# A change to a kernel

A Trainium2 kernel in raw Bass. Each change is traced through the code before it is run; then its result is given, and at the end why.

## The inputs

From the reference program:

~~~python
kernel_name = 'mk_decoder_postln_d2_seqx_r4_792e1f'
~~~

The reference program's inputs, by name, type and shape:

~~~text
x: float32 [8, 256, 256]
ctx_768: float32 [8, 256, 192]
L0_attn_W_qkv: float32 [256, 768]
L0_attn_b_qkv: float32 [768]
L0_attn_W_vconv: float32 [256, 3]
L0_xattn_Wv: float32 [128, 256]
L0_xattn_bv: float32 [128]
L0_xattn_Wt: float32 [128, 192]
L0_xattn_bt: float32 [128]
L0_ffn_w1_w: float32 [1024, 256]
L0_ffn_w1_s: float32 [1024]
L0_ffn_w2_w: float32 [1024, 256]
L0_ffn_w2_s: float32 [1024]
L0_ffn_h1_w: float32 [1024, 1024]
L0_ffn_h1_s: float32 [1024]
L0_ffn_h2_w: float32 [1024, 1024]
L0_ffn_h2_s: float32 [1024]
L0_ffn_w3_w: float32 [256, 1024]
L0_ffn_w3_s: float32 [256]
L1_attn_Wqkv: float32 [768, 256]
L1_attn_bqkv: float32 [768]
L1_attn_Wout: float32 [256, 256]
L1_attn_bout: float32 [256]
L1_attn_proj: float32 [16, 16, 64]
L1_xattn_Wq: float32 [256, 256]
L1_xattn_bq: float32 [256]
L1_xattn_Wk: float32 [192, 256]
L1_xattn_bk: float32 [256]
L1_xattn_Wv: float32 [192, 256]
L1_xattn_bv: float32 [256]
L1_xattn_Wo: float32 [256, 256]
L1_xattn_bo: float32 [256]
L1_ffn_gate_w: float32 [256, 8]
L1_ffn_w1: float32 [8, 256, 1024]
L1_ffn_b1: float32 [8, 1024]
L1_ffn_w2: float32 [8, 1024, 256]
L1_ffn_b2: float32 [8, 256]
~~~

## The kernel

This version passes the check below. Parts that the changes do not touch are left out, as marked.

~~~python
from contextlib import ExitStack
import numpy as np
import concourse.bass as bass
from concourse import mybir
F32 = mybir.dt.float32
F32R = mybir.dt.float32r
U32 = mybir.dt.uint32
ALU = mybir.AluOpType
ACT = mybir.ActivationFunctionType
AX = mybir.AxisListType
P = 128
B, S, D = 8, 256, 256
DC = 192
TT = S // P
NT = B * TT
KC = D // P
CK = DC // 2
HID = 1024
FC = HID // P
NH, DH, M = 16, 16, 64
NE = 8
SB = 512
NSB = B * S // SB
BPS = SB // S
EPS_LN = 1e-5
DELTA = 1e-6
CLAMP = 10000.0
MASKED = -2.0 ** 126
CW = 1024
TOPK = 2
BT = 256
XPB = B * S // BT
NBK = (TOPK * B * S - NE) // BT + NE
NONE = 1 << 20
PAIRS = NH // 2
QUADS = NH // 4
NPIECE = 2 * KC + 2 * FC + 2
BR = BT // P
PAIR = 2
NQ = FC // PAIR
AHEAD = 3
GATED_BANKS = ((6,), (7,), (5,), (0,), (1,), (3,))
GATED_EARLY = len(GATED_BANKS)
C_BANKS = (2, 4, 6, 7, 5, 0, 1, 3)
W1C, W2C = KC * HID + FC, FC * D + D
def f(ap):
    return ap.bitcast(F32)
class Line:
    def __init__(self, e, own):
        self.e, self.own, self.n, self.met = e, own, 0, {}
    def wait_ge(self, sem, value):
        if value > self.met.get(id(sem), 0):
            self.e.wait_ge(sem, value)
            self.met[id(sem)] = value
    def mark(self, made):
        made.then_inc(self.own, 1)
        self.n += 1
    def wait_own(self):
        self.wait_ge(self.own, self.n)
class Use:
    def __init__(self, bank, filled, full, drained, turn):
        self.ap, self.filled, self.full, self.drained, self.turn = bank, filled, full, drained, turn
        self.done = turn + 1
def in_rounds(items):
    order = []
    for n, (first, prio, name, args, at) in enumerate(items):
        for step, r in enumerate(range(at) if isinstance(at, int) else at):
            order.append((first + r, prio if isinstance(prio, int) else prio[step], first, n, name, step, args))
    return [x[4:] for x in sorted(order)]
def ab_steps():
    items = [(0, 0, "X", (0,), 1), (5, 0, "RC", (), 1), (0, 0, "WQ", (), 1)]
    items += [(max(0, b - 2), 0, "X", (b,), 1) for b in range(1, B)]
    items += [(4, 0, "P0", (), 1)]
    items += [(1 + b, 1, "A", (b,), 6) for b in range(B)]
    items += [(2, 0, "WB", (), 1)]
    items += [(6 + b, 0, "B", (b,), 7) for b in range(B)]
    items.append((9, 8, "P1", (), 1))
    items += [(min(16 + g, 18), 8, "G", divmod(g, 2), 1) for g in range(GATED_EARLY)]
    return in_rounds(items)
# ... lines 80 to 94 left out
def f_steps():
    return in_rounds([(NQ * j + q, 0, "BLK", (j, q), 5 if q == NQ - 1 else 4) for j in range(NBK) for q in range(NQ)])
def g_steps():
    return in_rounds([(b, 0, "SUM", (b,), 3) for b in range(B)])
AB, DE, FS, GS = ab_steps(), de_steps(), f_steps(), g_steps()
def bank_order():
    every, low, held, upper, wide = range(8), range(6), range(6, 8), range(4, 8), range(8, 10)
# ... lines 102 to 104 left out
    for name, step, args in AB:
# ... lines 106 to 117 left out
    for name, step, args in DE:
# ... lines 119 to 122 left out
        elif name == "QUAD" and step == 0:
            out.append((("D", "f", *args), wide))
        elif name == "QUAD" and step < 3:
            out.append((("D", "s", *args, step - 1), wide))
        elif name == "QUAD":
            out.append((("D", "a", *args), upper))
        elif name in ("DDR", "EDR"):
            out.append(((name[0], "t", *args), upper))
        elif name == "EPRE" and step:
            out.append((("E", "kqv"[step - 1], *args), upper))
        elif name == "PAIR" and step == 0:
            out.append((("E", "s", *args), wide))
        elif name == "PAIR" and step == 1:
            out += [(("E", "p", *args, i), upper) for i in range(2)]
        elif name == "PAIR" and args[1] % 2:
            out.append((("E", "a", args[0], args[1] // 2), upper))
        elif name in ("DFIN", "EFIN"):
            key = {0: "c", 1: "o", 3: "x", 5: "l", 7: "r"}.get(step)
            out += [((name[0], key, *args), upper)] if key else []
    out += [(("F", "n"), low), (("F", "i"), low), (("F", "x", 0), low)]
    for name, step, (j, q) in FS:
        if step == 0 and q == NQ - 2 and j + 1 < NBK:
            out.append((("F", "x", j + 1), low))
        if step == 0:
            out.append((("F", "h", j, q), low))
        elif step == 3 and q == 0:
            out.append((("F", "y", j), held))
    return out
def build(nc, a, out):
    ctx, mid, early, late = ExitStack(), ExitStack(), ExitStack(), ExitStack()
    first_pieces, dw_scope, part, fpart, cpart = (ExitStack() for _ in range(5))
    with ctx:
        def sem(name):
            return ctx.enter_context(nc.semaphore(name))
        def sb(name, shape, dt=F32, scope=ctx, side="left"):
            return scope.enter_context(nc.sbuf_tensor(name, shape, dt, side=side))
        def hilo(name, shape, scope, side="left"):
            return [sb(f"{name}_{n}", shape, F32R, scope, side) for n in ("hi", "lo")]
        def ring(n, make):
            return [make(i) for i in range(n)]
        psum = ctx.enter_context(nc.psum_tensor("bank", [P, 8 * 512], F32))
        banks = [psum[:, i * 512:(i + 1) * 512] for i in range(8)] + [psum[:, i * 1024:(i + 1) * 1024] for i in range(2)]
        filled, drained = [sem(f"filled{i}") for i in range(10)], [sem(f"drained{i}") for i in range(10)]
        fills, turns, nth, use, turns_before = [0] * 10, [0] * 10, {}, {}, {}
        for key, group in bank_order():
            stage = key[0]
            if stage in "DF" and stage not in turns_before:
                turns_before[stage] = list(turns)
            i = group[nth.get(group, 0) % len(group)]
            nth[group] = nth.get(group, 0) + 1
            fills[i] += key[:2] != ("F", "y")
            use[key] = Use(banks[i], filled[i], fills[i], drained[i], turns[i])
            turns[i] += 1
        own = {n: sem(f"own_{n}") for n in ("pe", "act", "dve", "pool")}
        x_tok = sb("x_tok", [P, NT, D])
        ident = sb("ident", [P, P])
# ... lines 179 to 181 left out
        shares = sb("shares", [P, NT, TOPK])
        before = sb("before", [P, P], F32R)
# ... lines 184 to 191 left out
        s_var, s_pow, s_scale, s_x, s_xhi = ({k: sem(f"ln{k}_{n}") for k in "ABCDE" if n != "xhi" or k != "E"}
                                             for n in ("var", "pow", "scale", "x", "xhi"))
# ... lines 194 to 201 left out
        x_rows = nc.dram_tensor("x_rows", (B * S, D), F32, kind="Internal").ap()
        y_rows = nc.dram_tensor("y_rows", (TOPK * B * S, D), F32, kind="Internal").ap()
        split_qk = ring(2, lambda i: nc.dram_tensor(f"split_qk{i}", (2, 2, 4, 4 * DH, KC * S), F32, kind="Internal").ap())
        slot_codes = nc.dram_tensor("slot_codes", (NE * B * S + BT, 1), U32, kind="Internal").ap()
        def xt(b):
            return [(xt_hi[:, k, b * S:(b + 1) * S], xt_lo[:, k, b * S:(b + 1) * S]) for k in range(KC)]
        def staged(i, source):
            n = int(np.prod(source.shape[1:]))
            return staging[i][0:source.shape[0], 0:n].rearrange("p (a b) -> p a b", a=source.shape[1])
# ... lines 211 to 215 left out
        wraw = ring(3, lambda i: sb(f"wraw{i}", [P, CW], F32, first_pieces, "right"))
# ... lines 217 to 246 left out
        def third(w, k):
            n = "qkv".index(k) * D
            return w[:, :, n:n + D]
        dw = hilo("dw", [P, KC, 3 * D], dw_scope)
        hid = ring(2, lambda i: hilo(f"hid{i}", [P, FC, SB], late, "right"))
        sg = ring(2, lambda i: sb(f"sg{i}", [P, SB], F32, late, "right"))
# ... lines 253 to 257 left out
        sbp = lambda name, shape, dt=F32: sb(name, shape, dt, part, "right")
# ... lines 259 to 288 left out
        dw_scope.close()
        mid.close()
        scale_e = float(DH) ** -0.5
        lim = CLAMP / scale_e
        l_db, l_eb = sem("l_db"), sem("l_eb")
        s_dwo, s_ew = sem("dwo"), sem("ew")
        s_xb, s_cthi = {k: sem(f"xb_{k}") for k in "DE"}, {k: sem(f"ct_hi_{k}") for k in "DE"}
        s_vone, s_prob = sem("ones"), sem("e_prob")
        s_qkhi, s_qklo, w_qk, l_qk = sem("e_qkhi"), sem("e_qklo"), ring(2, lambda i: sem(f"w_qk{i}")), ring(2, lambda i: sem(f"l_qk{i}"))
        s_rm, s_re, s_rf, s_rb, s_rs, s_sh = (sem(f"r_{n}") for n in ("m", "e", "f", "b", "s", "sh"))
        s_seen, s_slot = sem("r_seen"), sem("r_slot")
        w_rows, w_codes = ring(2, lambda i: sem(f"w_rows{i}")), ring(2, lambda i: sem(f"w_codes{i}"))
        sbf = lambda name, shape, dt=F32: sb(name, shape, dt, fpart, "right")
        w1raw, w2raw = ring(4, lambda i: sbf(f"w1raw{i}", [P, W1C])), ring(4, lambda i: sbf(f"w2raw{i}", [P, W2C]))
        w1 = ring(4, lambda i: hilo(f"w1{i}", [P, KC, PAIR * P], fpart, "right"))
        w2 = ring(6, lambda i: hilo(f"w2{i}", [P, PAIR, D], fpart, "right"))
        xg = ring(4, lambda i: sbf(f"xg{i}", [P, BR, D]))
        xgt = ring(2, lambda i: hilo(f"xgT{i}", [P, KC, BT], fpart, "right"))
        gh = ring(4, lambda i: hilo(f"gh{i}", [P, PAIR, BT], fpart, "right"))
        ysb = ring(3, lambda i: sbf(f"yblock{i}", [P, BR, D]))
        counts, ends, past = sbf("counts", [P, NE]), sbf("ends", [P, NE]), sbf("past", [P, NE])
        expert_of, row_stats, row_i = sbf("expert_of", [P, NBK]), sbf("row_stats", [P, 4]), sbf("row_i", [P, 1], U32)
        wrow_i = sbf("wrow_i", [P, NBK], U32)
        block_codes, block_codes_f = sbf("block_codes", [NBK, BT], U32), sbf("block_codes_f", [NBK, BT])
        code_f, token_f = sbf("code_f", [P, BR * NBK]), sbf("token_f", [P, BR * NBK])
        slot_i, token_i = sbf("slot_i", [P, BR * NBK], U32), sbf("token_i", [P, BR * NBK], U32)
        fpart.close()
        ycs = [sb(f"yc{b}", [P, TOPK, TT, D], F32, cpart, "right") for b in range(B)]
        cpart.close()
        l_w1, l_w2 = ring(4, lambda i: sem(f"l_w1{i}")), ring(4, lambda i: sem(f"l_w2{i}"))
        l_xg, l_bc = ring(4, lambda i: sem(f"l_xg{i}")), sem("l_bc")
        w_y = ring(3, lambda i: sem(f"w_y{i}"))
        l_yc = ring(B, lambda i: sem(f"l_yc{i}"))
        s_frow, s_fw, s_codes, s_slots, s_tok = (sem(f"f_{n}") for n in ("row", "w", "codes", "slots", "tok"))
        s_xghi, s_w1hi, s_w2hi, s_w1lo, s_w2lo, s_w2lp = (sem(f"f_{n}") for n in ("xghi", "w1hi", "w2hi", "w1lo", "w2lo", "w2lp"))
        s_gh, s_y = sem("f_gh"), sem("f_y")
        w_out = sem("w_out")
        def product(pe, o, pairs, start=True, stop=True):
            n = len(pairs)
            for i, ((sh, sl), (mh, ml)) in enumerate(pairs):
                pe.e.matmul(o, sl, mh, start=start and i == 0, stop=False)
                pe.e.matmul(o, sh, ml, start=False, stop=False)
                made = pe.e.matmul(o, sh, mh, start=False, stop=stop and i == n - 1)
            return made
        def transposes(pe, parts):
            for dst, src in parts:
                n = src.shape[0]
                made = pe.e.transpose(dst, src, ident[0:n, 0:n])
            return made
        def quarters(ap, tile):
            return [(ap[:, c * S + t * P:c * S + (t + 1) * P], tile[:, t, c * P:(c + 1) * P]) for c in range(KC) for t in range(TT)]
        def ln_stats(dve, fam, b, r):
            stats, mv, rstd = ln[fam][b % 2]
            dve.wait_own()
            for t in range(TT):
                made = dve.e.bn_stats(stats[:, t, :], r[:, t, :])
            dve.mark(made)
            dve.wait_own()
            dve.wait_ge(s_x[fam], b - 1)
            for t in range(TT):
                made = dve.e.bn_aggr(mv[:, t, :], stats[:, t, :])
            dve.mark(made)
            dve.wait_own()
            dve.e.tensor_scalar(rstd[:, :], mv[:, :, 1], EPS_LN, None, ALU.add).then_inc(s_var[fam], 1)
        def ln_pow(pool, fam, b):
            _, _, rstd = ln[fam][b % 2]
            pool.wait_ge(s_const, 1)
            pool.wait_ge(s_var[fam], b + 1)
            pool.e.tensor_tensor(rstd[:, :], rstd[:, :], minus_half[:, 0:TT], ALU.pow).then_inc(s_pow[fam], 1)
        def ln_scale(dve, fam, b):
            _, mv, rstd = ln[fam][b % 2]
            dve.wait_ge(s_pow[fam], b + 1)
            dve.e.scalar_tensor_tensor(out=mv[:, :, 0], in0=mv[:, :, 0], scalar=-1.0, in1=rstd[:, :], op0=ALU.mult,
                                       op1=ALU.mult).then_inc(s_scale[fam], 1)
        def ln_apply(act, fam, k, r):
            _, mv, rstd = ln[fam][k % 2]
            b = k % B
            act.wait_ge(s_scale[fam], k + 1)
            for t in range(TT):
                made = act.e.activation(x_tok[:, b * TT + t, :], r[:, t, :], ACT.Identity, scale=rstd[:, t:t + 1],
                                        bias=mv[:, t, 0:1])
            made.then_inc(s_x[fam], 1)
        def ln_pe(pe, fam, b):
            u = use[fam, "x", b]
            pe.wait_ge(l_ident, 32)
            pe.wait_ge(s_x[fam], b + 1)
            pe.wait_ge(u.drained, u.turn)
            transposes(pe, quarters(u.ap, x_tok[:, b * TT:(b + 1) * TT, :])).then_inc(u.filled, 1)
        def ln_hi(act, fam, b, hi):
            u = use[fam, "x", b]
            act.wait_ge(u.filled, u.full)
            act.e.activation(hi, u.ap[:, :].rearrange("p (c t) -> p c t", c=KC), ACT.Identity).then_inc(s_xhi[fam], 1)
        def ln_lo(dve, fam, b, hi, lo):
            u = use[fam, "x", b]
            dve.wait_ge(s_xhi[fam], b + 1)
            dve.e.tensor_tensor(lo, u.ap[:, :].rearrange("p (c t) -> p c t", c=KC), f(hi), ALU.subtract).then_inc(u.drained, 1)
        def xt_part(x, b):
            return x[:, :, b * S:(b + 1) * S]
        def wait_x(line, b):
            line.wait_ge(*((s_xdve, b + 1) if b < 2 else (s_xpool, b - 1)))
        def wait_xt(line, stage, b):
            u = use[stage, "x", b]
            line.wait_ge(u.drained, u.done)
        def stored(line, b, which):
            line.wait_ge(w_qk[which], 16 * 8 * b)
        def piece_done(m):
            s, n = divmod(m, NPIECE)
            if n < 4:
                return use["C", "g", s, 2 * n + 1, 1]
            return use["C", "h", s, (n - 4) // FC, (n - 4) % FC] if n < NPIECE - 2 else use["C", "y", s * BPS + BPS - 1]
        def one_hot(line, b):
            r = rt[b % 2]
            oh, idf = r[:, :, 3:5, :], r[:, :, 6, :]
            line.wait_ge(l_rt, 16 * 5)
            line.wait_ge(s_rf, b + 1)
            for t in range(TT):
                for j in range(TOPK):
                    made = line.e.tensor_scalar(oh[:, t, j, :], iota8[:, :], idf[:, t, j:j + 1], None, ALU.is_equal)
            line.mark(made)
            line.wait_own()
            line.e.tensor_tensor(both[b % 2][:, :, :], oh[:, :, 0, :], oh[:, :, 1, :], ALU.add).then_inc(s_rb, 1)
        def set_shares(line, b):
            r = rt[b % 2]
            line.wait_ge(s_rs, b + 1)
            for t in range(TT):
                made = line.e.tensor_scalar(shares[:, b * TT + t, :], r[:, t, 2, 0:TOPK], r[:, t, 5, 3:4], 1.0, ALU.mult, ALU.mult)
            made.then_inc(s_sh, 1)
        def add_seen(line, b):
            u = use["E", "r", b]
            line.wait_ge(u.filled, u.full)
            line.wait_ge(s_seen, b)
            line.wait_ge(s_rb, b + 1)
            line.mark(line.e.tensor_tensor(seen[:, :], f(seen[:, :]), f(both[b % 2][:, 0, :]), ALU.add))
            line.wait_own()
            line.e.tensor_tensor(seen[:, :], f(seen[:, :]), f(both[b % 2][:, 1, :]), ALU.add).then_inc(s_seen, 1)
        def w1_cols(j, q):
            return w1raw[j % 4][:, 0:KC * HID].rearrange("p (k n) -> p k n", k=KC)[:, :, q * PAIR * P:(q + 1) * PAIR * P]
        def w2_cols(j, q):
            return w2raw[j % 4][:, q * PAIR * D:(q + 1) * PAIR * D].rearrange("p (k n) -> p k n", k=PAIR)
        def pool_program(pool):
            def split(pair, raw, done):
                pool.mark(pool.e.tensor_scalar(pair[0], raw, 1.0, 0.0, ALU.mult, ALU.add))
                pool.wait_own()
                pool.e.tensor_tensor(pair[1], raw, f(pair[0]), ALU.subtract).then_inc(done, 1)
            def piece(m):
                pool.wait_ge(l_piece[m % 3], 16 * (m // 3 + 1))
                if m >= 3:
                    old = piece_done(m - 3)
                    pool.wait_ge(old.filled, old.full)
                split([w[:, :] for w in wpiece[m % 3]], wraw[m % 3][:, :], s_piece)
            def context(n):
                pool.wait_ge(l_ctx[n % 2], 16 * (n // 2 + 1))
                if n >= 2:
                    old = use["B", "v", n - 2] if n < B + 2 else use["E", "v", n - 2 - B]
                    pool.wait_ge(old.filled, old.full)
                split([c[:, :, :] for c in ctx_t[n % 2]], ctx_raw[n % 2 if n < B else 0], s_ctx)
# ... lines 445 to 448 left out
            for name, step, args in AB:
# ... lines 450 to 463 left out
                elif name == "A":
                    b, = args
                    if step == 0:
# ... lines 467 to 472 left out
                        for c in range(KC):
                            pool.e.tensor_scalar(uT[b % 2][:, c, :], vpad[b % 2][:, c, 2:S + 2], wconv[:, c, 2:3], 1.0,
                                                 ALU.mult, ALU.mult).then_inc(s_u, 1)
                    elif step == 3:
                        ln_pow(pool, "A", b)
# ... lines 478 to 497 left out
            def add_bias(stage, b, bo, l_bo, n_bo):
                before_it = "C" if stage == "D" else "D"
                old = use[before_it, "x", b]
                pool.wait_ge(l_bo, n_bo)
                pool.wait_ge(s_x[before_it], b + 1)
                pool.wait_ge(old.filled, old.full)
                for t in range(TT):
                    x = x_tok[:, b * TT + t, :]
                    made = pool.e.tensor_tensor(x, x, bo[:, :], ALU.add)
                made.then_inc(s_xb[stage], 1)
# ... lines 508 to 560 left out
            def gather(dst, rows, index, done):
                pool.e.indirect_dma_start(dst, None, rows, bass.IndirectOffsetOnAxis(ap=index, axis=0)).then_inc(done, 16)
            def gather_weights(j):
                pool.wait_ge(s_fw, 1)
                if j >= 4:
                    old = use["F", "h", j - 4, NQ - 1]
                    pool.wait_ge(old.drained, old.done)
                gather(w1raw[j % 4][:, :], a["F_w1"], wrow_i[:, j:j + 1], l_w1[j % 4])
                if j >= 4:
                    old = use["F", "y", j - 4]
                    pool.wait_ge(old.drained, old.done)
                gather(w2raw[j % 4][:, :], a["F_w2"], wrow_i[:, j:j + 1], l_w2[j % 4])
            def gather_x(j):
                pool.wait_ge(s_tok, 1)
                for i in range(2):
                    pool.wait_ge(w_rows[i], 16 * B // 2)
                if j >= 4:
                    old = use["F", "x", j - 4]
                    pool.wait_ge(old.filled, old.full)
                for t in range(BR):
                    gather(xg[j % 4][:, t, :], x_rows, token_i[:, t * NBK + j:t * NBK + j + 1], l_xg[j % 4])
            def split_w(n):
                pool.wait_ge(s_w2hi, n + 1)
                pool.e.tensor_tensor(w2[n % 6][1][:, 1, :], w2_cols(*divmod(n, NQ))[:, 1, :], f(w2[n % 6][0][:, 1, :]),
                                     ALU.subtract).then_inc(s_w2lp, 1)
            pool.wait_ge(s_frow, 1)
            for i in range(2):
# ... lines 588 to 596 left out
            for name, step, (j, q) in FS:
# ... lines 598 to 604 left out
                elif step == 4:
# ... lines 606 to 608 left out
                    for t in range(BR):
                        pool.e.indirect_dma_start(
                            y_rows, bass.IndirectOffsetOnAxis(ap=slot_i[:, t * NBK + j:t * NBK + j + 1], axis=0),
                            ysb[j % 3][:, t, :], None, bounds_check=TOPK * B * S - 1, oob_is_err=False).then_inc(w_y[j % 3], 16)
            for name, step, (b,) in GS:
                if step == 0:
                    ln_pow(pool, "C", B + b)
        def sync_program(sp):
            def load(dst, src, done):
                sp.e.dma_start(dst, src).then_inc(done, 16)
            def piece(m):
                if m >= 3:
                    sp.wait_ge(s_piece, m - 2)
                load(wraw[m % 3][:, :], a["C_w"][m % NPIECE], l_piece[m % 3])
            for name, step, args in AB:
                if name == "X":
                    b, = args
                    if b >= 2:
                        sp.wait_ge(*((s_xdve, b - 1) if b < 4 else (s_xpool, b - 3)))
                    load(xraw[b % 2][:, :, :], a["xT"][:, :, b * S:(b + 1) * S], l_xt[b % 2])
                    if b == 0:
# ... lines 630 to 704 left out
            for name, step, args in DE:
# ... lines 706 to 711 left out
                elif name == "EFIN" and step == 4:
                    sp.wait_ge(s_x["E"], b + 1)
                    load(x_rows[b * S:(b + 1) * S, :].rearrange("(t p) d -> p t d", p=P), x_tok[:, b * TT:(b + 1) * TT, :], w_rows[b % 2])
            for i in range(3):
# ... lines 716 to 728 left out
        def tensor_program(pe):
            def gated(s, o, mat):
                u, m = use["C", "g", s, o, mat], s * NPIECE + o // 2
                wh, wl = wpiece[m % 3]
                cols = slice(s * SB, (s + 1) * SB)
                terms = []
                for k in range(KC):
                    c0 = ((mat * 2 + o % 2) * KC + k) * P
                    terms.append(((wh[:, c0:c0 + P], wl[:, c0:c0 + P]), (xt_hi[:, k, cols], xt_lo[:, k, cols])))
                pe.wait_ge(s_piece, m + 1)
                pe.wait_ge(u.drained, u.turn)
                product(pe, u.ap[:, :], terms).then_inc(u.filled, 1)
# ... lines 741 to 881 left out
            def drain_heads(stage, b, c):
                u, last = use[stage, "t", b, c], use[stage, "a", b, 2 * c + 1]
                pe.wait_ge(last.drained, last.done)
                pe.wait_ge(u.drained, u.turn)
                into = u.ap[:, :].rearrange("p (t q h) -> p t q h", t=TT, q=2)
                transposes(pe, [(into[:, t, q], acc[stage][:, q, t * P:(t + 1) * P]) for t in range(TT) for q in range(2)]).then_inc(u.filled, 1)
# ... lines 888 to 1067 left out
            pe.wait_ge(u.drained, u.turn)
            pe.e.matmul(u.ap[:, 0:NE], ones_r[:, :], seen[:, :], start=True, stop=True).then_inc(u.filled, 1)
            u = use["F", "i"]
            pe.wait_ge(s_codes, 1)
            pe.wait_ge(u.drained, u.turn)
            transposes(pe, [(u.ap[:, t * NBK:(t + 1) * NBK], block_codes_f[:, t * P:(t + 1) * P]) for t in range(BR)]).then_inc(u.filled, 1)
            def block_x(j):
                u = use["F", "x", j]
                pe.wait_ge(l_xg[j % 4], 16 * BR * (j // 4 + 1))
                pe.wait_ge(u.drained, u.turn)
                transposes(pe, [(u.ap[:, c * BT + t * P:c * BT + (t + 1) * P], xg[j % 4][:, t, c * P:(c + 1) * P])
                                for c in range(KC) for t in range(BR)]).then_inc(u.filled, 1)
            block_x(0)
            for name, step, (j, q) in FS:
                n = j * NQ + q
                if step == 0:
                    if q == NQ - 2 and j + 1 < NBK:
                        block_x(j + 1)
                    (h1, l1), (xh, xl) = w1[n % 4], xgt[j % 2]
                    u, ux = use["F", "h", j, q], use["F", "x", j]
                    pe.wait_ge(ux.drained, ux.done)
                    pe.wait_ge(s_w1lo, n + 1)
                    pe.wait_ge(u.drained, u.turn)
                    for i in range(PAIR):
                        fcols = slice(i * P, (i + 1) * P)
                        made = product(pe, u.ap[:, i * BT:(i + 1) * BT],
                                       [((h1[:, k, fcols], l1[:, k, fcols]), (xh[:, k, :], xl[:, k, :])) for k in range(KC)])
                    made.then_inc(u.filled, 1)
                elif step == 3:
                    (gh_h, gh_l), (h2, l2) = gh[n % 4], w2[n % 6]
                    u, hidden = use["F", "y", j], use["F", "h", j, q]
                    if q == 0:
                        pe.wait_ge(u.drained, u.turn)
                    pe.wait_ge(hidden.drained, hidden.done)
                    pe.wait_ge(s_w2lo, n + 1)
                    pe.wait_ge(s_w2lp, n + 1)
                    for i in range(PAIR):
                        fc = q * PAIR + i
                        for t in range(BR):
                            st = slice(t * P, (t + 1) * P)
                            for k, (hh, ww) in enumerate(((gh_l, h2), (gh_h, l2), (gh_h, h2))):
                                made = pe.e.matmul(u.ap[:, t * D:(t + 1) * D], hh[:, i, st], ww[:, i, :],
                                                   start=fc == 0 and k == 0 and t == 0, stop=fc == FC - 1 and k == 2,
                                                   skip_group_check=True)
                    made.then_inc(s_y, 1)
        def scalar_program(act):
            act.wait_ge(s_const, 1)
            act.e.activation(small_a[0][:, 8:12], minus_half[:, :], ACT.Exp)
            for name, step, args in AB:
                if name == "A":
                    b, = args
                    ub = {k: use["A", k, b] for k in "qkvscupo"}
                    if step == 0:
                        act.wait_ge(l_ab, 32)
                        for k in "vqk":
                            u, which = ub[k], "qkv".index(k)
                            act.wait_ge(u.filled, u.full)
                            if b < 2:
                                act.wait_ge(s_vz, 2)
                            elif k == "v":
                                act.wait_ge(s_conv, b - 1)
                            else:
                                old = use["A", "s", b - 2]
                                act.wait_ge(old.filled, old.full)
                            for c in range(KC):
                                dst = vpad[b % 2][:, c, 1:S + 1] if k == "v" else (qa if k == "q" else ka)[b % 2][:, c, :]
                                made = act.e.activation(dst, u.ap[:, c * S:(c + 1) * S], ACT.Identity,
                                                        bias=bqkv[:, which * KC + c:which * KC + c + 1])
                            made.then_inc(u.drained, 1)
                    elif step == 1:
                        u, pr, small = ub["s"], prob_a[b % 2], small_a[b % 3]
                        nmx, den = small[:, 2:4], small[:, 4:6]
                        act.wait_ge(s_nm, b + 1)
# ... lines 1141 to 1150 left out
                        act.e.activation(ctok[b % 2][:, :, :], ub["c"].ap[:, :].rearrange("p (t d) -> p t d", t=TT),
                                         ACT.Identity).then_inc(ub["c"].drained, 1)
                        act.wait_ge(ub["u"].filled, ub["u"].full)
                        act.e.activation(utok[b % 2][:, :, :], ub["u"].ap[:, :].rearrange("p (t d) -> p t d", t=TT),
                                         ACT.Identity).then_inc(ub["u"].drained, 1)
                    elif step == 2:
                        u = ub["p"]
                        act.wait_ge(u.filled, u.full)
                        if b >= 2:
                            old = use["A", "o", b - 2]
                            act.wait_ge(old.filled, old.full)
                        act.e.activation(probt_a[b % 2][:, :], u.ap[:, 0:3 * P], ACT.Identity).then_inc(s_phi, 1)
                    elif step == 4:
                        ln_apply(act, "A", b, resid[b % 2])
# ... lines 1165 to 1204 left out
            for s in range(NSB):
                act.wait_ge(l_ffn, 32)
                for n in range(4):
                    for b in range((s - 1) * BPS, s * BPS) if s and n == 2 else ():
                        ln_apply(act, "C", b, resid[b % 3])
                    for oo in range(2):
# ... lines 1211 to 1213 left out
                        if o >= 2 or s:
                            old = use["C", "g", *divmod(s * FC + o - 2, FC), 1]
                            act.wait_ge(old.drained, old.done)
                        act.e.activation(sg[o % 2][:, :], u.ap[:, :], ACT.Silu, scale=scl[:, 0, o:o + 1]).then_inc(u.drained, 1)
                for layer in range(2):
                    for o in range(FC):
                        u = use["C", "h", s, layer, o]
                        act.wait_ge(u.filled, u.full)
                        act.e.activation(u.ap[:, :], u.ap[:, :], ACT.Gelu, scale=scl[:, 2 + layer, o:o + 1]).then_inc(s_hid, 1)
            act.wait_ge(s_piece, NSB * NPIECE)
            ln_hi(act, "C", 0, xd[0][:, :, :])
            def keep_sums(stage, b, i):
                u = use[stage, "a", b, i]
                act.wait_ge(u.filled, u.full)
                if b or i >= 2:
                    old = use[stage, "t", *divmod(b * KC + i // 2 - 1, KC)]
                    act.wait_ge(old.filled, old.full)
                act.e.activation(acc[stage][:, i % 2, :], u.ap[:, 0:S], ACT.Identity).then_inc(u.drained, 1)
            def finish(stage, step, b):
                if step == 0:
                    u = use[stage, "c", b]
                    act.wait_ge(u.filled, u.full)
                    if b:
                        old = use[stage, "o", b - 1]
                        act.wait_ge(old.filled, old.full)
                    act.e.activation(cT2[stage][0][:, :, :], u.ap[:, :].rearrange("p (c s) -> p c s", c=KC),
                                     ACT.Identity).then_inc(s_cthi[stage], 1)
                elif step == 2:
                    ln_apply(act, stage, b, resid[b % 2 if stage == "D" else 2])
            for name, step, args in DE:
# ... lines 1244 to 1294 left out
                elif name == "PAIR" and step == 1:
# ... lines 1296 to 1301 left out
                    for i in range(2):
                        u = use["E", "p", b, p, i]
                        act.wait_ge(u.filled, u.full)
                        act.e.activation(prob_e[n % 3][:, i, :, :], u.ap[:, :].rearrange("p (k s) -> p k s", k=TT), ACT.Exp,
                                         scale=scale_e).then_inc(u.drained, 1)
                elif name == "PAIR" and step == 2 and args[1] % 2:
                    b, p = args
                    keep_sums("E", b, p // 2)
                elif name == "EFIN":
                    b, = args
                    finish("E", step, b)
                    if step == 3:
                        u = use["E", "x", b]
                        act.wait_ge(u.filled, u.full)
                        if b:
                            old = use["E", "l", b - 1]
                            act.wait_ge(old.filled, old.full)
                        act.e.activation(xtf[:, :, :], u.ap[:, :].rearrange("p (c t) -> p c t", c=KC), ACT.Identity).then_inc(u.drained, 1)
                    elif step == 5:
                        r = rt[b % 2]
                        act.wait_ge(s_rm, b + 1)
                        for t in range(TT):
                            made = act.e.activation(r[:, t, 1, :], r[:, t, 0, :], ACT.Exp, bias=r[:, t, 5, 0:1],
                                                    accum_out=r[:, t, 5, 1:2])
                        made.then_inc(s_re, 1)
            def split_w(n):
                j, q = divmod(n, NQ)
                act.wait_ge(l_w1[j % 4], 16 * (j // 4 + 1))
                if n >= 4:
                    old = use["F", "h", *divmod(n - 4, NQ)]
                    act.wait_ge(old.filled, old.full)
                act.e.activation(w1[n % 4][0][:, :, :], w1_cols(j, q), ACT.Identity).then_inc(s_w1hi, 1)
                act.wait_ge(l_w2[j % 4], 16 * (j // 4 + 1))
                act.wait_ge(s_y, n - 5)
                act.e.activation(w2[n % 6][0][:, :, :], w2_cols(j, q), ACT.Identity).then_inc(s_w2hi, 1)
            def block_x(j):
                u = use["F", "x", j]
                act.wait_ge(u.filled, u.full)
                if j >= 2:
                    old = use["F", "h", j - 2, NQ - 1]
                    act.wait_ge(old.filled, old.full)
                act.e.activation(xgt[j % 2][0][:, :, :], u.ap[:, :].rearrange("p (c t) -> p c t", c=KC), ACT.Identity).then_inc(s_xghi, 1)
            for n in range(AHEAD):
                if n == AHEAD - 1:
                    block_x(0)
                split_w(n)
            for name, step, (j, q) in FS:
                n = j * NQ + q
                if step == 0:
                    if n + AHEAD < NBK * NQ:
                        split_w(n + AHEAD)
                    if q == NQ - 2 and j + 1 < NBK:
                        block_x(j + 1)
                    u = use["F", "h", j, q]
                    act.wait_ge(u.filled, u.full)
                    for i in range(PAIR):
                        c, cols = KC * HID + q * PAIR + i, slice(i * BT, (i + 1) * BT)
                        made = act.e.activation(u.ap[:, cols], u.ap[:, cols], ACT.Gelu, bias=w1raw[j % 4][:, c:c + 1])
                    made.then_inc(s_gh, 1)
            for name, step, (b,) in GS:
                if step == 2:
                    ln_apply(act, "C", B + b, x_tok[:, b * TT:(b + 1) * TT, :])
        def vector_program(dve):
            def x_split(b):
                raw = xraw[b % 2]
                hi, lo = (x[:, :, b * S:(b + 1) * S] for x in (xt_hi, xt_lo))
                dve.wait_ge(l_xt[b % 2], 16 * (b // 2 + 1))
                dve.mark(dve.e.tensor_copy(hi, raw[:, :, :]))
                dve.wait_own()
                dve.e.tensor_tensor(lo, raw[:, :, :], f(hi), ALU.subtract).then_inc(s_xdve, 1)
            def w_split(pair, raw, done):
                dve.mark(dve.e.tensor_copy(pair[0], raw))
                dve.wait_own()
                dve.e.tensor_tensor(pair[1], raw, f(pair[0]), ALU.subtract).then_inc(done, 1)
            for name, step, args in AB:
                if name == "X" and args[0] < 2:
                    x_split(*args)
                elif name == "WQ":
                    for n, k in enumerate("vqk"):
                        dve.wait_ge(l_wqkv[n], 16)
                        w_split([third(w, k) for w in wqkv], third(staged(0, a["A_wqkv"]), k), s_wqkv)
                elif name == "RC":
                    dve.wait_ge(l_stage[1], 32)
                    dve.e.tensor_copy(before[:, :], staging[1][:, 0:P]).then_inc(s_before, 1)
                elif name == "A":
                    b, = args
                    ub = {k: use["A", k, b] for k in "qkvscupo"}
                    small = small_a[b % 3]
                    mx, nmx, den, rin = (small[:, 2 * j:2 * j + 2] for j in range(4))
# ... lines 1391 to 1403 left out
                    elif step == 1:
# ... lines 1405 to 1408 left out
                        dve.wait_own()
                        dve.e.tensor_scalar(nmx, mx, -scale_a, None, ALU.mult).then_inc(s_nm, 1)
                    elif step == 2:
                        u = ub["p"]
# ... lines 1413 to 1417 left out
                        dve.e.scalar_tensor_tensor(out=ndiag_a[b % 2][:, :, :], in0=u.ap[:, :].rearrange("p (t k) -> p t k", t=TT)[:, :, 0:P],
                                                   scalar=-1.0, in1=ident[:, None, :].to_broadcast([P, TT, P]), op0=ALU.mult,
                                                   op1=ALU.mult).then_inc(u.drained, 1)
                        dve.wait_ge(ub["s"].drained, ub["s"].done)
                        dve.mark(dve.e.reciprocal(rin, den))
                    elif step == 3:
# ... lines 1424 to 1426 left out
                        dve.wait_ge(l_x[b % 2], 16 * (b // 2 + 1))
                        dve.wait_ge(s_x["A"], b - 1)
                        for t in range(TT):
                            made = dve.e.scalar_tensor_tensor(out=r[:, t, :], in0=u.ap[:, t * D:(t + 1) * D], scalar=rin[:, t:t + 1],
# ... lines 1431 to 1438 left out
                elif name == "B":
# ... lines 1440 to 1445 left out
                    elif step == 4:
# ... lines 1447 to 1449 left out
                        dve.e.scalar_tensor_tensor(out=recb[:, :, :], in0=recb[:, :, :], scalar=1e8,
                                                   in1=ud.ap[:, :].rearrange("p (t s) -> p t s", t=TT), op0=ALU.min,
                                                   op1=ALU.mult).then_inc(ud.drained, 1)
                        dve.wait_ge(ud.drained, ud.done)
                        dve.wait_ge(s_x["A"], b + 1)
                        dve.wait_ge(s_x["B"], b)
                        dve.mark(dve.e.tensor_tensor(r[:, :, :], recb[:, :, :], x_tok[:, b * TT:(b + 1) * TT, :], ALU.add))
                        ln_stats(dve, "B", b, r)
                    elif step == 5:
                        ln_scale(dve, "B", b)
                    elif step == 6:
                        ln_lo(dve, "B", b, xt_part(xt_hi, b), xt_part(xt_lo, b))
            def into_hidden(s, part, o, u):
                hi, lo = hid[part % 2]
                if part == 1:
# ... lines 1465 to 1475 left out
            for s in range(NSB):
# ... lines 1477 to 1499 left out
                for b in seqs:
                    u, r = use["C", "y", b], resid[b % 3]
                    dve.wait_ge(u.filled, u.full)
                    dve.wait_ge(s_x["C"], b - 2)
                    for t in range(TT):
                        made = dve.e.tensor_tensor(r[:, t, :], u.ap[:, t * D:(t + 1) * D], s3b[:, :], ALU.mult)
                    made.then_inc(u.drained, 1)
                    dve.wait_ge(u.drained, u.done)
                    dve.wait_ge(s_x["B"], b + 1)
                    dve.mark(dve.e.tensor_tensor(r[:, :, :], r[:, :, :], x_tok[:, b * TT:(b + 1) * TT, :], ALU.add))
                    ln_stats(dve, "C", b, r)
            def values(stage, b, v, bias, last):
                u = use[stage, "v", b]
                if last:
                    dve.wait_ge(last.filled, last.full)
                dve.wait_ge(s_vone, 3)
                dve.wait_ge(u.filled, u.full)
                for t in range(TT):
                    made = dve.e.tensor_tensor(v[:, t, :, 0:DH], u.ap[:, t * D:(t + 1) * D].rearrange("p (h d) -> p h d", d=DH),
                                               bias[:, :].rearrange("p (h d) -> p h d", d=DH), ALU.add)
                made.then_inc(u.drained, 1)
# ... lines 1521 to 1541 left out
            def finish(stage, step, b):
# ... lines 1543 to 1548 left out
                elif step == 1:
                    u, r = use[stage, "o", b], resid[b % 2 if stage == "D" else 2]
                    dve.wait_ge(u.filled, u.full)
                    dve.wait_ge(s_xb[stage], b + 1)
                    dve.wait_ge(s_x["C"], B)
                    dve.wait_ge(s_x[stage], b - 1 if stage == "D" else b)
                    dve.e.tensor_tensor(r[:, :, :], u.ap[:, :].rearrange("p (t d) -> p t d", t=TT), x_tok[:, b * TT:(b + 1) * TT, :],
                                        ALU.add).then_inc(u.drained, 1)
                    dve.wait_ge(u.drained, u.done)
                    ln_stats(dve, stage, b, r)
                elif step == 2:
                    ln_scale(dve, stage, b)
            for name, step, args in DE:
# ... lines 1562 to 1569 left out
                elif name == "QUAD" and step in (1, 2):
# ... lines 1571 to 1576 left out
                    dve.e.tensor_tensor(aw[n % 4][:, :, :], u.ap[:, :].rearrange("p (g s) -> p g s", g=2)[:, :, 0:3 * P],
                                        mask_d[:, None, :].to_broadcast([P, 2, 3 * P]), ALU.mult).then_inc(u.drained, 1)
                elif name in ("DDR", "EDR"):
                    drain_heads(name[0], *args)
# ... lines 1581 to 1604 left out
                elif name == "EFIN":
# ... lines 1606 to 1610 left out
                    if step == 5:
                        u = use["E", "l", b]
                        dve.wait_ge(u.filled, u.full)
                        dve.wait_ge(s_seen, b - 1)
                        dve.wait_ge(s_sh, b - 1)
                        dve.e.tensor_copy(lg, u.ap[:, 0:TT * NE].rearrange("p (t e) -> p t e", t=TT)).then_inc(u.drained, 1)
                        dve.wait_ge(u.drained, u.done)
                        dve.e.tensor_reduce(small[:, :, 0], lg, AX.X, ALU.max, negate=True).then_inc(s_rm, 1)
                    elif step == 6:
                        dve.wait_ge(s_re, b + 1)
# ... lines 1621 to 1644 left out
                    elif step == 7:
# ... lines 1646 to 1657 left out
                        dve.e.scalar_tensor_tensor(out=slot[b % 2][:, :, :], in0=idf[:, :, 0:TOPK], scalar=float(B * S),
                                                   in1=rank[:, :, 0:TOPK], op0=ALU.mult, op1=ALU.add).then_inc(s_slot, 1)
            u = use["F", "n"]
            dve.wait_ge(u.filled, u.full)
# ... lines 1662 to 1692 left out
            dve.wait_own()
            dve.e.tensor_scalar(wrow_i[:, :], expert_of[:, :], float(P), row_no[:, 0:1], ALU.mult, ALU.add).then_inc(s_fw, 1)
            dve.wait_ge(l_bc, 16)
            dve.e.tensor_copy(block_codes_f[:, :], block_codes[:, :]).then_inc(s_codes, 1)
            u = use["F", "i"]
            dve.wait_ge(u.filled, u.full)
            dve.e.tensor_copy(code_f[:, :], u.ap[:, 0:BR * NBK]).then_inc(u.drained, 1)
            dve.wait_ge(u.drained, u.done)
            dve.e.tensor_copy(slot_i[:, :], code_f[:, :]).then_inc(s_slots, 1)
# ... lines 1702 to 1706 left out
            def split_w(n):
                j, q = divmod(n, NQ)
                dve.wait_ge(s_w1hi, n + 1)
                dve.e.tensor_tensor(w1[n % 4][1][:, :, :], w1_cols(j, q), f(w1[n % 4][0][:, :, :]), ALU.subtract).then_inc(s_w1lo, 1)
                dve.wait_ge(s_w2hi, n + 1)
                dve.e.tensor_tensor(w2[n % 6][1][:, 0, :], w2_cols(j, q)[:, 0, :], f(w2[n % 6][0][:, 0, :]),
                                    ALU.subtract).then_inc(s_w2lo, 1)
            def block_x(j):
                u = use["F", "x", j]
                dve.wait_ge(s_xghi, j + 1)
                dve.e.tensor_tensor(xgt[j % 2][1][:, :, :], u.ap[:, :].rearrange("p (c t) -> p c t", c=KC), f(xgt[j % 2][0][:, :, :]),
                                    ALU.subtract).then_inc(u.drained, 1)
            for n in range(AHEAD):
                if n == AHEAD - 1:
                    block_x(0)
                split_w(n)
            for name, step, (j, q) in FS:
                n = j * NQ + q
                if step == 0:
                    u, (hi, lo) = use["F", "h", j, q], gh[n % 4]
                    src = u.ap[:, :].rearrange("p (u s) -> p u s", u=PAIR)
                    dve.wait_ge(s_gh, n + 1)
                    dve.wait_ge(s_y, n - 3)
                    dve.mark(dve.e.tensor_copy(hi[:, :, :], src))
                    dve.wait_own()
                    dve.e.tensor_tensor(lo[:, :, :], src, f(hi[:, :, :]), ALU.subtract).then_inc(u.drained, 1)
                    if q == NQ - 2 and j + 1 < NBK:
                        block_x(j + 1)
                    if n + AHEAD < NBK * NQ:
                        split_w(n + AHEAD)
                elif step == 3 and q == NQ - 1:
                    u = use["F", "y", j]
                    dve.wait_ge(s_y, n + 1)
                    dve.wait_ge(w_y[j % 3], 16 * BR * (j // 3))
                    dve.e.tensor_tensor(ysb[j % 3][:, :, :], u.ap[:, :].rearrange("p (t d) -> p t d", t=BR),
                                        w2raw[j % 4][:, None, FC * D:W2C].to_broadcast([P, BR, D]), ALU.add).then_inc(u.drained, 1)
            for name, step, (b,) in GS:
                if step == 0:
                    dve.wait_ge(l_yc[b], 32)
                    dve.wait_ge(s_x["E"], b + 1)
                    dve.wait_ge(s_sh, B)
                    for k in range(TOPK):
                        dve.wait_own()
                        for t in range(TT):
                            n = b * TT + t
                            made = dve.e.scalar_tensor_tensor(out=x_tok[:, n, :], in0=ycs[b][:, k, t, :], scalar=shares[:, n, k:k + 1],
                                                              in1=x_tok[:, n, :], op0=ALU.mult, op1=ALU.add)
                        dve.mark(made)
                    ln_stats(dve, "C", B + b, x_tok[:, b * TT:(b + 1) * TT, :])
                elif step == 2:
                    ln_scale(dve, "C", B + b)
        block = ctx.enter_context(nc.Block())
        @block.tensor
        def _(e):
            tensor_program(Line(e, own["pe"]))
        @block.scalar
        def _(e):
            scalar_program(Line(e, own["act"]))
        @block.vector
        def _(e):
            vector_program(Line(e, own["dve"]))
        @block.gpsimd
        def _(e):
            pool_program(Line(e, own["pool"]))
        @block.sync
        def _(e):
            sync_program(Line(e, None))
def kernel(**inputs):
    import concourse.bacc as _bacc
    from concourse.bass_utils import run_bass_kernel_spmd as _run
    g = {k: np.asarray(v) for k, v in inputs.items()}
    def rows(w, n=P):
        return w.reshape(w.shape[0] // n, n, *w.shape[1:]).swapaxes(0, 1)
    def cols(v):
        return v.reshape(-1, P).T
    def wide(v):
        return np.broadcast_to(v, (P, v.shape[0]))
# ... lines 1784 to 1837 left out
    aps = {k: nc.dram_tensor(f"in_{k}", arrays[f"in_{k}"].shape, mybir.dt.from_np(arrays[f"in_{k}"].dtype),
                             kind="ExternalInput").ap() for k in laid}
    out = nc.dram_tensor("out_x", (NT, P, D), F32, kind="ExternalOutput").ap()
# ... lines 1841 to 1844 left out
~~~

## The check

Each version is built for the chip and then run in the instruction-level simulator with its race detector on. The run must end, and the outputs must be finite and agree with the reference within bounds. A version can fail by a data race, a semaphore race, a deadlock, NaN or inf, wrong values, a read of memory that it has not written, or a refusal by the build. The simulator fills memory that was never written with NaN and refuses most reads of bytes that still belong to an earlier tile. The race detector takes semaphore waits and drains, with what follows from them, as order. Queue order serves between TensorE's matmuls and transposes, except in the row-tile case below; on another engine it does not order a compute instruction's write after an earlier compute instruction's read, whatever the distance. It also counts as data races, when nothing orders them, two engines on one PSUM bank and 32-partition quadrant, reads included; two matmuls from different row tiles of one tiling mode into one bank and quadrant; and two Pool instructions in which different Q7 cores both read or both write the same 16 partitions, the cores being counted from each operand's start partition. A wait on an engine's compute instruction covers its earlier compute instructions. Most reads of SBUF or PSUM bytes last written under another tensor's name are refused, padding included.

## Change 1, to the kernel above

~~~diff
--- before.py
+++ after.py
@@ -39,6 +39,7 @@
 PAIR = 2
 NQ = FC // PAIR
 AHEAD = 3
+B_DIAG = NT * TOPK // 2
 GATED_BANKS = ((6,), (7,), (5,), (0,), (1,), (3,))
 GATED_EARLY = len(GATED_BANKS)
 C_BANKS = (2, 4, 6, 7, 5, 0, 1, 3)
@@ -147,7 +148,7 @@
             out.append((("F", "h", j, q), low))
         elif step == 3 and q == 0:
             out.append((("F", "y", j), held))
-    return out
+    return out + [(("G", "s", b), (b,)) for b in range(B)]
 def build(nc, a, out):
     ctx, mid, early, late = ExitStack(), ExitStack(), ExitStack(), ExitStack()
     first_pieces, dw_scope, part, fpart, cpart = (ExitStack() for _ in range(5))
@@ -313,7 +314,11 @@
         code_f, token_f = sbf("code_f", [P, BR * NBK]), sbf("token_f", [P, BR * NBK])
         slot_i, token_i = sbf("slot_i", [P, BR * NBK], U32), sbf("token_i", [P, BR * NBK], U32)
         fpart.close()
-        ycs = [sb(f"yc{b}", [P, TOPK, TT, D], F32, cpart, "right") for b in range(B)]
+        ycs = []
+        for b in range(B):
+            if b == 6:
+                sb("room_of_w1raw3", [P, W1C + 24], F32, cpart, "right")
+            ycs.append(sb(f"yc{b}", [P, TOPK, TT, D], F32, cpart, "right"))
         cpart.close()
         l_w1, l_w2 = ring(4, lambda i: sem(f"l_w1{i}")), ring(4, lambda i: sem(f"l_w2{i}"))
         l_xg, l_bc = ring(4, lambda i: sem(f"l_xg{i}")), sem("l_bc")
@@ -322,7 +327,13 @@
         s_frow, s_fw, s_codes, s_slots, s_tok = (sem(f"f_{n}") for n in ("row", "w", "codes", "slots", "tok"))
         s_xghi, s_w1hi, s_w2hi, s_w1lo, s_w2lo, s_w2lp = (sem(f"f_{n}") for n in ("xghi", "w1hi", "w2hi", "w1lo", "w2lo", "w2lp"))
         s_gh, s_y = sem("f_gh"), sem("f_y")
-        w_out = sem("w_out")
+        w_out, s_dshare = sem("w_out"), sem("dshare")
+        def share_diag(n, k):
+            i = n * TOPK + k
+            held = (w1raw, w2raw)[i // B_DIAG][(NBK - 4) % 4]
+            return held[:, i % B_DIAG * P:(i % B_DIAG + 1) * P]
+        def summed(b):
+            return use["G", "s", b].ap[:, :].rearrange("p (t d) -> p t d", t=TT)
         def product(pe, o, pairs, start=True, stop=True):
             n = len(pairs)
             for i, ((sh, sl), (mh, ml)) in enumerate(pairs):
@@ -1110,6 +1121,19 @@
                                                    start=fc == 0 and k == 0 and t == 0, stop=fc == FC - 1 and k == 2,
                                                    skip_group_check=True)
                     made.then_inc(s_y, 1)
+            for name, step, (b,) in GS:
+                if step == 0:
+                    u = use["G", "s", b]
+                    pe.wait_ge(s_x["E"], b + 1)
+                    pe.wait_ge(s_dshare, (b + 1) * TT * TOPK)
+                    pe.wait_ge(l_yc[b], 32)
+                    pe.wait_ge(u.drained, u.turn)
+                    for t in range(TT):
+                        n, o = b * TT + t, u.ap[:, t * D:(t + 1) * D]
+                        pe.e.matmul(o, ident[:, :], x_tok[:, n, :], start=True, stop=False)
+                        for k in range(TOPK):
+                            made = pe.e.matmul(o, share_diag(n, k), ycs[b][:, k, t, :], start=False, stop=k == TOPK - 1)
+                    made.then_inc(u.filled, 1)
         def scalar_program(act):
             act.wait_ge(s_const, 1)
             act.e.activation(small_a[0][:, 8:12], minus_half[:, :], ACT.Exp)
@@ -1341,6 +1365,23 @@
                     old = use["F", "h", j - 2, NQ - 1]
                     act.wait_ge(old.filled, old.full)
                 act.e.activation(xgt[j % 2][0][:, :, :], u.ap[:, :].rearrange("p (c t) -> p c t", c=KC), ACT.Identity).then_inc(s_xghi, 1)
+            def diagonals(n):
+                part = n - (NBK - 3) * NQ
+                if part < 0:
+                    return
+                act.wait_ge(s_sh, B)
+                if part < 2 * NQ:
+                    act.wait_ge(s_w1lo, (NBK - 3) * NQ)
+                    mine = range(2 * part, 2 * part + 2)
+                else:
+                    old = use["F", "y", NBK - 4]
+                    act.wait_ge(old.drained, old.done)
+                    act.wait_ge(s_w2lo, (NBK - 3) * NQ)
+                    act.wait_ge(s_w2lp, (NBK - 3) * NQ)
+                    mine = range(4 * part - 4 * NQ, 4 * part - 4 * NQ + 4)
+                for i in mine:
+                    act.e.activation(share_diag(*divmod(i, TOPK)), ident[:, :], ACT.Identity,
+                                     scale=shares[:, i // TOPK, i % TOPK:i % TOPK + 1]).then_inc(s_dshare, 1)
             for n in range(AHEAD):
                 if n == AHEAD - 1:
                     block_x(0)
@@ -1358,9 +1399,10 @@
                         c, cols = KC * HID + q * PAIR + i, slice(i * BT, (i + 1) * BT)
                         made = act.e.activation(u.ap[:, cols], u.ap[:, cols], ACT.Gelu, bias=w1raw[j % 4][:, c:c + 1])
                     made.then_inc(s_gh, 1)
+                    diagonals(n)
             for name, step, (b,) in GS:
                 if step == 2:
-                    ln_apply(act, "C", B + b, x_tok[:, b * TT:(b + 1) * TT, :])
+                    ln_apply(act, "C", B + b, summed(b))
         def vector_program(dve):
             def x_split(b):
                 raw = xraw[b % 2]
@@ -1742,17 +1784,9 @@
                                         w2raw[j % 4][:, None, FC * D:W2C].to_broadcast([P, BR, D]), ALU.add).then_inc(u.drained, 1)
             for name, step, (b,) in GS:
                 if step == 0:
-                    dve.wait_ge(l_yc[b], 32)
-                    dve.wait_ge(s_x["E"], b + 1)
-                    dve.wait_ge(s_sh, B)
-                    for k in range(TOPK):
-                        dve.wait_own()
-                        for t in range(TT):
-                            n = b * TT + t
-                            made = dve.e.scalar_tensor_tensor(out=x_tok[:, n, :], in0=ycs[b][:, k, t, :], scalar=shares[:, n, k:k + 1],
-                                                              in1=x_tok[:, n, :], op0=ALU.mult, op1=ALU.add)
-                        dve.mark(made)
-                    ln_stats(dve, "C", B + b, x_tok[:, b * TT:(b + 1) * TT, :])
+                    u = use["G", "s", b]
+                    dve.wait_ge(u.filled, u.full)
+                    ln_stats(dve, "C", B + b, summed(b))
                 elif step == 2:
                     ln_scale(dve, "C", B + b)
         block = ctx.enter_context(nc.Block())
~~~

### Trace

1. Hunks in order.
   - `B_DIAG = NT * TOPK // 2` is a new constant.
   - `bank_order` gains eight uses `("G","s",b)`, each on the one-bank group `(b,)`.
   - The `ycs` ring gets a spacer `room_of_w1raw3` of W1C+24 floats before yc6.
   - New names: semaphore `s_dshare`; helper `share_diag`, over `w1raw`/`w2raw` slot `(NBK-4)%4`; helper `summed`, a PSUM view.
   - TensorE gets a GS loop: identity times `x_tok`, plus two diagonal products, into bank b.
   - ScalarE gets `diagonals(n)`, called after each Gelu; its last `ln_apply` now reads PSUM.
   - VectorE loses the share-weighted sum and its waits, and runs `ln_stats` on PSUM.

2. Constants. NBK = (4096-8)//256+8 = 15+8 = 23; the slot is 19%4 = 3; B_DIAG = 16. `w1raw[3]` is 2056 floats wide and `w2raw[3]` 2304. Sixteen diagonals of 128 columns fill columns 0..2047 of each. The bias columns, 2048 and up in both, are not overwritten. `divmod(i, TOPK)` followed by `n * TOPK + k` returns i, and i//16 is 0 or 1.

3. Trips of `diagonals`. `part = n - 80`.
   - n=79 returns.
   - n=80 writes i=0,1, and n=87 (part 7) writes 14,15.
   - n=88 (part 8) starts at 4*8-16 = 16 and writes 16..19.
   - n=91 writes 28..31.

   All 32 are written once, in index order, by one engine, so `s_dshare` ends at 32. TensorE waits for `(b + 1) * TT * TOPK`, which is 4 for b=0, 16 for b=3 and 32 for b=7. The largest index read is 2*(2b+1)+1 = 4b+3, so the count covers it.

4. Are earlier readers of `w1raw[3]` finished when ScalarE overwrites it? Its last block is j=19, n=76..79. `act.wait_ge(s_w1lo, (NBK - 3) * NQ)` waits for 80, which is VectorE's low split through n=79. Each of those followed `dve.wait_ge(s_w1hi, n + 1)`, so ScalarE's own high reads are ordered too, without leaning on queue order. The Gelu bias reads touch only columns 2048 and up. The block-19 gather was awaited by `act.wait_ge(l_w1[j % 4], ...)`, and the next user of the slot would be block 23, which does not exist.

5. The same for `w2raw[3]`. Its readers are ScalarE (`s_w2hi`), VectorE row 0 (`s_w2lo`), Pool row 1 (`s_w2lp`) and VectorE's bias in the y evacuation of block 19. The new waits are `s_w2lo` 80, `s_w2lp` 80 and the drained value of `use["F","y",19]`. VectorE and Pool each waited on `s_w2hi`, so all four readers precede the write.

6. Can these waits stall ScalarE for ever? At n=80, VectorE's split 79 was issued in its n=76 step, and ScalarE had signalled `s_gh` for 80 before calling `diagonals(n)`. At n=88 the wait is for y of block 19, evacuated in round 79+3 = 82, which needs nothing later than Gelu 82 or so and w splits already issued. `s_sh` reached B in the removed code as well and its producer belongs to the E stage. No cycle appears.

7. Does a yc load land on the diagonals before TensorE reads them? Offsets from the start of `fpart`, in bytes:
   - w1raw slots are 8224 each, so w1raw3 is 24672..32896.
   - w2raw0 is 32896..42112, and w2raw3 is 60544..69760.
   - yc tensors are 4096 each, so yc0..yc5 end at 24576.
   - The spacer is 2080*4 = 8320, ending at 32896.
   - yc6 and yc7 run 32896..41088, inside w2raw0.

   All sizes are multiples of 32. `fpart.close()` comes before the first of them, so the two scopes start at the same place. Slot 3 of both rings is untouched, and the spacer is never written. The total, 41088, is below what `fpart` already holds.

8. yc6 and yc7 now overwrite w2raw0 rather than w1raw3. The load lines in `sync_program` are left out (only `for i in range(3):` shows). The last readers of w2raw0 are block 20's splits and its bias add. Pool's split goes through `s_w2lp` to TensorE, then `s_y`, then VectorE's write of `ysb`, then the scatter counted by `w_y[2]`. The loads fetch y rows that any block may have scattered, so they depend on all the scatters; the new location is covered by the same chain as the old one.

9. Banks. Group `(b,)` has one member, so index b is taken every time, whatever `nth` is for the shared key `(6,)`. Each G use has `turn` equal to all earlier uses of that index, and `fills` rises by one. Banks 0..5 were last used by F "h"/"x", drained by VectorE; banks 6 and 7 by F "y" of blocks 22 and 21, also drained. `pe.wait_ge(u.drained, u.turn)` closes reuse. Wide uses lie before F. Would the missing `drained` increment of G hang anything? No use follows G on any bank.

10. Accumulation. For t=0: start, middle, stop on columns 0..255. Then t=1 starts in the same bank. The Trainium skill's PSUM page says `first_mm` clears bits over the whole bank, not data; the t=0 group has already ended, so its sums stay. The output is 256 fp32 columns in one bank. Operands are all F32, stationary [128,128], moving [128,256]: legal. diag^T times yc scales row p by its share, so the result is x + s0*y0 + s1*y1, as before. Off-diagonal entries are 0 times share, finite.

11. Neighbours in G. TensorE waits `s_x["E"]`, `s_dshare` and `l_yc[b]` 32, replacing the removed VectorE waits; `s_sh` is reached through `s_dshare`. VectorE waits `u.filled`, then `bn_stats` reads PSUM. ScalarE writes `x_tok` only after `s_scale`, which follows pow, `s_var`, the statistics and `filled`, hence TensorE's read. Reading bank b by VectorE then ScalarE is ordered by the same chain, while TensorE fills other banks.

12. The `ln` buffers. At round r VectorE does scale(B+r-2), then stats(B+r), which waits `s_x["C"]` ≥ B+r-1: the apply of B+r-2, already released. `stats` reuse is covered by `dve.wait_own()`.

13. ScalarE's reads in `diagonals`: `ident` was loaded before TensorE's transposes, whose `filled` values ScalarE waited on. `shares` follows `s_sh` = 8, and its slice is a [P,1] scale. The reads of ident are SBUF to SBUF, legal for the engine.

14. Weighing: no fault is met. The riskiest new access is ScalarE's write of diagonals over `w1raw[3]` and `w2raw[3]` and their survival beside the yc loads; it is closed by `act.wait_ge(s_w2lp, (NBK - 3) * NQ)` with its companions, and by the spacer ending exactly at 32896. The remaining doubt is the unseen load lines. The forecast is that the version passes.

Verdict before the run: it passes the check (chance of passing: 87 in 100).

### Result

The version passed the check. It also gave the right result on a Trainium2 chip.

## Why change 1 passed

A near version failed with a data race:

~~~text
RaceCondition: Single-core race (core 0)
READ(w1raw3) without proper synchronization with prior op WRITE(yc6) that updates l_yc6 to 16, but this READ only waited on l_yc6 >= 0. The prior op is SDMA packets on HWDGE queue of SP (qSPDynamicHW) engines 0,1,2,3,4,5,6,7,8,9,10,11,12,13,14,15 (#318 on engine 0).
Prior Instruction I-17505 :  SP DMACopy out=[dt.float32@yc6_set:[[1024, 128], [256, 2], [1, 256]]] in=[dt.float32@y_rows_set+393216:[[256, 128], [32768, 2], [1, 256]]] queue=qSPDynamicHW mode=Copy oob_is_err=True cce_op=AluOpType.bypass single_packet=False ant_dge_precooked=True  update:S[l_yc6]+=16
[cut]
~~~

From that version to this one:

~~~diff
--- before.py
+++ after.py
@@ -315,5 +315,9 @@
         slot_i, token_i = sbf("slot_i", [P, BR * NBK], U32), sbf("token_i", [P, BR * NBK], U32)
         fpart.close()
-        ycs = [sb(f"yc{b}", [P, TOPK, TT, D], F32, cpart, "right") for b in range(B)]
+        ycs = []
+        for b in range(B):
+            if b == 6:
+                sb("room_of_w1raw3", [P, W1C + 24], F32, cpart, "right")
+            ycs.append(sb(f"yc{b}", [P, TOPK, TT, D], F32, cpart, "right"))
         cpart.close()
         l_w1, l_w2 = ring(4, lambda i: sem(f"l_w1{i}")), ring(4, lambda i: sem(f"l_w2{i}"))
~~~

The riskiest place is memory reuse between `ycs` and the diagonals that `share_diag` keeps in slot 3 of `w1raw` and `w2raw`. `fpart.close()` precedes `ycs`, so both scopes begin at the same place. In bytes from there, `w1raw3` is 24672..32896.

Without the spacer, yc6 is 24576..28672 and yc7 28672..32768, both inside or across `w1raw3`. The near version's message shows exactly this: SP's DMA writes yc6, and a READ of `w1raw3` has waited on `l_yc6` only for 0. The reader is cut off; likely it is TensorE's matmul on `share_diag`, since for b=0..3 it takes its stationary operand from `w1raw3` and waits `l_yc[b]` for its own b only.

`sb("room_of_w1raw3", [P, W1C + 24], ...)` takes 8320 bytes, 24576..32896, so yc6 and yc7 become 32896..41088, inside `w2raw0`, and slot 3 of both rings (`w2raw3` is 60544..69760) is left alone. The deciding rule, from the message and the check: a DMA write onto aliased bytes that still hold kept data must be ordered after their last read, or miss them.

Overwriting the weights themselves is safe because `diagonals` waits for 80 on `s_w1lo`, `s_w2lo` and `s_w2lp`, and for the drain of y in block 19.

The trace in hindsight. The forecast was right. Step 7 decided it: it added up the offsets and showed the spacer ending at 32896, where `w1raw3` ends; the near version's race confirms the danger there. Step 9's "F "y" of blocks 22 and 21" for banks 6 and 7 rests on left-out lines of `bank_order`, which could swap the two; `pe.wait_ge(u.drained, u.turn)` serves either way. Step 8 admits that the yc load lines are left out; the pass with the race detector on settles that doubt for the simulator, and the separate chip run gave the right result.

To carry over. When data is kept in a buffer of a closed scope, add up the byte offsets of every later tensor that reuses that scope's space, and check that its DMA writes either miss the kept bytes or are ordered after their last read.
